# A change to a kernel

A Trainium2 kernel in raw Bass. Each change is traced through the code before it is run; then its result is given, and at the end why.

## The inputs

From the reference program:

~~~python
kernel_name = 'mk_gnn_ffn_d4_gnn_r16_c24d12'
~~~

The reference program's inputs, by name, type and shape:

~~~text
x: float32 [3125, 256]
src: int32 [53125]
dst: int32 [53125]
edge_attr_64: float32 [53125, 64]
edge_weight: float32 [53125]
L0_gnn_W: float32 [256, 256]
L0_gnn_b: float32 [256]
L0_gnn_a_src: float32 [1, 8, 32]
L0_gnn_a_trg: float32 [1, 8, 32]
L0_ffn_Wr: float32 [256, 8]
L0_ffn_br: float32 [8]
L0_ffn_W1: float32 [8, 256, 512]
L0_ffn_b1: float32 [8, 512]
L0_ffn_W2: float32 [8, 512, 256]
L0_ffn_b2: float32 [8, 256]
L0_ffn_gamma: float32 [256]
L0_ffn_beta: float32 [256]
L1_gnn_weight: float32 [256, 256]
L1_ffn_router_w1: float32 [256, 128]
L1_ffn_router_b1: float32 [128]
L1_ffn_router_w2: float32 [128, 6]
L1_ffn_router_b2: float32 [6]
L1_ffn_expert_w1: float32 [6, 256, 256]
L1_ffn_expert_b1: float32 [6, 256]
L1_ffn_expert_w2: float32 [6, 256, 256]
L1_ffn_expert_b2: float32 [6, 256]
L1_ffn_expert_w3: float32 [6, 256, 256]
L1_ffn_expert_b3: float32 [6, 256]
L2_gnn_W1: float32 [256, 256]
L2_gnn_b1: float32 [256]
L2_gnn_W2: float32 [256, 256]
L2_gnn_b2: float32 [256]
L2_gnn_W3: float32 [256, 256]
L2_gnn_b3: float32 [256]
L2_ffn_router_w: float32 [32, 256]
L2_ffn_router_b: float32 [32]
L2_ffn_W1: float32 [32, 256, 64]
L2_ffn_b1: float32 [32, 64]
L2_ffn_W2: float32 [32, 64, 256]
L2_ffn_b2: float32 [32, 256]
L3_gnn_W1: float32 [320, 256]
L3_gnn_b1: float32 [256]
L3_gnn_W2: float32 [256, 256]
L3_gnn_b2: float32 [256]
L3_gnn_Wg: float32 [320, 256]
L3_gnn_bg: float32 [256]
L3_gnn_gamma: float32 [256]
L3_gnn_beta: float32 [256]
L3_ffn_gamma: float32 [256]
L3_ffn_beta: float32 [256]
L3_ffn_Wr: float32 [256, 8]
L3_ffn_br: float32 [8]
L3_ffn_W1: float32 [8, 256, 512]
L3_ffn_b1: float32 [8, 512]
L3_ffn_W2: float32 [8, 512, 256]
L3_ffn_b2: float32 [8, 256]
~~~

## The kernel

This version passes the check below. Parts that the changes do not touch are left out, as marked.

~~~python
from contextlib import ExitStack
import concourse.bass as bass
from concourse import mybir
F32 = mybir.dt.float32
I32 = mybir.dt.int32
ALU = mybir.AluOpType
ACT = mybir.ActivationFunctionType
X = mybir.AxisListType.X
RMAX = bass.bass_isa.ReduceOp.max
P = 128
NT = 25
N = P * NT
REAL = 3125
LASTP = REAL - P * (NT - 1)
EC = 128
NCH = 416
ER = 4
D = 256
KD = D // 128
RING = 5
LOT = 8
# ... lines 22 to 30 left out
CW = N + 128
QUARTERS = ((0, 6), (6, 6), (12, 6), (18, 7))
CR = 8
CWID = 7 * P
ZC = CW // 8
# ... lines 36 to 39 left out
class Signal:
    def __init__(self, sem):
        self.sem = sem
        self.base = 0
    def at(self, n):
        return n + self.base
    def passed(self, n):
        self.base += n
class Signals:
    def __init__(self, sig):
        self.loaded = sig("loaded")
        self.chain = sig("chain")
        self.act_step = sig("act_step")
        self.pe_step = sig("pe_step")
        self.pool_step = sig("pool_step")
# ... lines 55 to 59 left out
        self.evicted = sig("evicted")
        self.xn_copied = sig("xn_copied")
        self.stored = sig("stored")
        self.used = sig("used")
        self.one_hot = sig("one_hot")
        self.agg_ready = sig("agg_ready")
# ... lines 66 to 70 left out
        self.y_ready = sig("y_ready")
        self.y_done = sig("y_done")
        self.pre_ready = sig("pre_ready")
        self.relu_done = sig("relu_done")
        self.gpre_done = sig("gpre_done")
        self.gate_done = sig("gate_done")
        self.core_ready = sig("core_ready")
        self.msg_done = sig("msg_done")
        self.edges_in = sig("edges_in")
        self.cleared = sig("cleared")
        self.runs_in = sig("runs_in")
        self.targets_stored = sig("targets_stored")
        self.sorted = sig("sorted")
        self.diagonal = sig("diagonal")
        self.var_ready = sig("var_ready")
# ... lines 86 to 91 stand in the diff
        self.steps = steps
        self.count = 0
    def mark(self, ins):
        self.count += 1
        ins.then_inc(self.steps.sem, 1)
    def wait(self):
        self.eng.wait_ge(self.steps.sem, self.steps.at(self.count))
class Carver:
    def __init__(self, flat):
        self.flat = flat
        self.used = 0
    def take(self, partitions, columns):
        self.used += columns
        return self.flat[0:partitions, self.used - columns:self.used]
def rounds(eng, count, body):
# ... lines 107 to 111 left out
def build_in(nc, io, out, ctx):
    def sb(name, shape, dt=F32, c=ctx):
        return c.enter_context(nc.sbuf_tensor(name, shape, dt))
    def sig(name):
        return Signal(ctx.enter_context(nc.semaphore(name)))
# ... lines 117 to 119 left out
    featT = sb("featT", [128, KD, N + EC])
    stage = sb("stage", [128, RING, 512])
    ident = sb("ident", [128, 128])
    iota = sb("iota", [EC, EC])
    ones = sb("ones", [128, 128])
    src_i = sb("src_i", [EC, NCH], I32)
    dloc = sb("dloc", [EC, NCH])
    ew = sb("ew", [EC, NCH])
    base_i = sb("base_i", [1, NCH // ER, ER], I32)
# ... lines 129 to 131 left out
    ps = ctx.enter_context(nc.psum_tensor("ps", [128, 8, 512], F32))
# ... lines 133 to 139 left out
    cell = sb("cell", [128, RUN], I32, early)
    times_seen = sb("times_seen", [128, RUN], F32, early)
    head = sb("head", [128, 1], F32, early)
# ... lines 143 to 149 left out
    reads = [0]
    def starts(eng, ns, m):
        reads[0] += 1
        regs = [eng.alloc_register(f"window{reads[0]}_{r}") for r in range(ER)]
        ns.load(regs, base_i[0:1, bass.ds(m, 1), :].rearrange("p a r -> p (a r)"))
        return [ns.snap(r, donate=True, min_val=0, max_val=N - 1) for r in regs]
    def dram(name, shape):
        return nc.dram_tensor(name, shape, F32).ap()
    t_att = dram("t_att", [N, AROW])
    t_tgt = dram("t_tgt", [N + EC, 2 * HEADS])
    t_row = dram("t_row", [N, D])
    t_dst = dram("t_dst", [128, RUN])
    t_cells = dram("t_cells", [N * CW + 128 * RUN, 1])
    t_count = t_cells[0:N * CW, :].rearrange("(s w) a -> s (w a)", w=CW)
# ... lines 164 to 183 left out
    def count_cells(dve):
        ch, c0 = g.sorted, sorted_by(len(merges))
# ... lines 186 to 188 left out
        dve.wait_ge(ch.sem, ch.at(c0))
        nc.vector.memset(again[:, 0:1], 0.0).then_inc(ch.sem, 1)
        nc.vector.memset(fresh[:, RUN - 1:RUN], 1.0).then_inc(ch.sem, 1)
        nc.vector.tensor_tensor(again[:, 1:RUN], found[:, 1:RUN], found[:, 0:RUN - 1], ALU.is_equal).then_inc(ch.sem, 1)
        nc.vector.tensor_tensor(fresh[:, 0:RUN - 1], found[:, 1:RUN], found[:, 0:RUN - 1], ALU.not_equal).then_inc(ch.sem, 1)
        dve.wait_ge(ch.sem, ch.at(c0 + 4))
        nc.vector.tensor_tensor_scan(times_seen[:], again, ones[:, 0:1].to_broadcast([128, RUN]), 0.0, ALU.mult, ALU.add).then_inc(ch.sem, 1)
        nc.vector.tensor_tensor(found, found, trash, ALU.subtract).then_inc(ch.sem, 1)
        dve.wait_ge(ch.sem, ch.at(c0 + 6))
        nc.vector.tensor_tensor(found, found, fresh, ALU.mult).then_inc(ch.sem, 1)
        dve.wait_ge(ch.sem, ch.at(c0 + 7))
        nc.vector.tensor_tensor(found, found, trash, ALU.add).then_inc(ch.sem, 1)
        dve.wait_ge(ch.sem, ch.at(c0 + 8))
# ... lines 202 to 214 left out
    def count_loops(dve, c0):
# ... lines 216 to 219 left out
        dve.wait_ge(ch.sem, ch.at(c0 + 1))
        nc.vector.tensor_scalar(near, number, 1.0 / (CW + 1), ROUND, ALU.mult, ALU.add).then_inc(ch.sem, 1)
        dve.wait_ge(ch.sem, ch.at(c0 + 2))
        nc.vector.tensor_scalar(near, near, ROUND, float(CW + 1), ALU.subtract, ALU.mult).then_inc(ch.sem, 1)
        dve.wait_ge(ch.sem, ch.at(c0 + 3))
        nc.vector.tensor_tensor(near, near, number, ALU.is_equal).then_inc(ch.sem, 1)
        dve.wait_ge(ch.sem, ch.at(c0 + 4))
        nc.vector.tensor_tensor(times_seen[:], times_seen[:], near, ALU.add).then_inc(ch.sem, 1)
    def write_loops(sp, first, tiles):
        with nc.allow_non_contiguous_dma(reason="one cell of each row"):
# ... lines 230 to 232 left out
        def _(pool):
            count_edges(pool, many)
    def normalize(tag, src, gamma=None, beta=None, to_xn=False, to_featT=False, table=None, scale=None, add_to_x=False, count=0):
        with ExitStack() as c:
            gb = sb(tag + "_gb", [P, 2, D], F32, c) if gamma is not None else None
            mean2, diff, m2, var, sd, rstd, mean = (small[:, k, :] for k in range(7))
            PRE = NT + 6
            PER = 2 if gamma is not None else 0
            LOT_STEPS = RING + 3
            with nc.Block() as block:
# ... lines 243 to 258 left out
                def _(dve):
# ... lines 260 to 272 left out
                    nc.vector.scalar_tensor_tensor(var, var, D / 4.0, m2, ALU.mult, ALU.add).then_inc(g.pool_step.sem, 1)
                    dve.wait_ge(g.pool_step.sem, g.pool_step.at(1))
                    nc.vector.tensor_scalar(var, var, 1.0 / D, EPS, ALU.mult, ALU.add).then_inc(ch.sem, 1)
                    dve.wait_ge(g.act_step.sem, g.act_step.at(1))
                    nc.vector.reciprocal(rstd, sd).then_inc(g.pool_step.sem, 1)
                    dve.wait_ge(g.pool_step.sem, g.pool_step.at(2))
                    if scale is not None:
                        nc.vector.tensor_tensor(rstd, rstd, scale[:], ALU.mult).then_inc(g.pool_step.sem, 1)
                        dve.wait_ge(g.pool_step.sem, g.pool_step.at(3))
# ... lines 282 to 304 left out
                    def add_lot(i, first):
                        c0 = PRE + LOT_STEPS * i
                        if not first:
                            dve.wait_ge(ch.sem, ch.at(c0))
# ... lines 309 to 313 left out
                        for q, op in ((0, ALU.mult), (1, ALU.add)):
                            dve.wait_ge(ch.sem, ch.at(c0 + RING + q))
                            nc.vector.tensor_tensor(lot, lot, gb[:, q:q + 1, :].to_broadcast([P, RING, D]), op).then_inc(ch.sem, 1)
                        dve.wait_ge(ch.sem, ch.at(c0 + RING + 2))
# ... lines 318 to 321 left out
                def _(act):
                    act.wait_ge(g.chain.sem, g.chain.at(PRE))
                    nc.scalar.activation(sd, var, ACT.Sqrt).then_inc(g.act_step.sem, 1)
                    def body(i, first):
                        for j in range(RING):
                            n = RING * i + j
                            if to_xn:
                                act.wait_ge(g.rows_ready.sem, g.rows_ready.at(n + 1))
                                nc.scalar.copy(xn[:, bass.ds(n, 1), :].rearrange("p a d -> p (a d)"), stage[0:P, j, 0:D]).then_inc(g.xn_copied.sem, 1)
                            if to_featT:
                                act.wait_ge(g.turned.sem, g.turned.at(n + 1))
                                nc.scalar.copy(featT[:, :, bass.ds(P * n, P)],
                                               ps[:, j, 0:KD * P].rearrange("p (k t) -> p k t", k=KD)).then_inc(g.evicted.sem, 1)
# ... lines 335 to 337 left out
                def _(pe):
                    def body(i, first):
                        for j in range(RING):
                            n = RING * i + j
                            pe.wait_ge(g.rows_ready.sem, g.rows_ready.at(n + 1))
                            if not first:
                                pe.wait_ge(g.evicted.sem, g.evicted.at(n - RING + 1))
# ... lines 345 to 382 left out
    def scales(dve, chain, i, done, offset=True, by=None):
# ... lines 384 to 411 left out
    def tiles(load, turn_weights, pe_ops, dve_ops, per, sp_rows=None, feat=featT, extra=False, count=0):
# ... lines 413 to 504 left out
    def begin(hst, own, shift, top, zeros, sums):
# ... lines 506 to 513 left out
        with ExitStack() as c:
# ... lines 515 to 521 left out
            part = sb("part", [128, 2], F32, c)
# ... lines 523 to 656 left out
                    act.dma_start(run_i[:, 1, :], io["dst_run"]).then_inc(g.runs_in.sem, 16)
# ... lines 658 to 744 left out
    def att_pass(own, hst, shift, top, sums, zeros):
        LOTS = AL
        with ExitStack() as c:
# ... lines 748 to 758 left out
            EB, AB, BANKS = 0, 2, 6
            t_flat = t_dst.rearrange("p r -> (p r)")
            with nc.Block() as block:
                @block.gpsimd
                def _(pool):
                    gathers(pool, t_att, rows, R, g.msg_done)
# ... lines 765 to 848 left out
                def _(act):
# ... lines 850 to 854 left out
                    def by_target(m, i, h, first):
# ... lines 856 to 861 left out
                        last.then_inc(g.evicted.sem, 1)
                        act.wait_ge(g.evicted.sem, g.evicted.at(m + 1))
                        nc.scalar.activation(lot, lot, ACT.Relu, bias=1.0, scale=-2.0).then_inc(g.turned.sem, 1)
                    def one_hots(m, i, h, first):
                        if not first:
                            act.wait_ge(g.agg_ready.sem, g.agg_ready.at(ER * (m - LOTS + 1)))
# ... lines 868 to 875 left out
                def _(pe):
# ... lines 877 to 884 left out
                    def products(m, i, h, first):
                        pe.wait_ge(g.one_hot.sem, g.one_hot.at(m + 1))
                        for j in range(ER):
# ... lines 888 to 894 left out
                            bank = AB + s % BANKS
                            for k in range(KD):
                                nc.tensor.matmul(ps[:, bank, k * EC:(k + 1) * EC], msg[:, s, k * 128:(k + 1) * 128], hot[:, s, :], start=True, stop=True)
                            nc.tensor.matmul(ps[0:EX, bank, KD * EC:KD * EC + EC], msg[:, s, D:D + EX], hot[:, s, :], start=True, stop=True).then_inc(g.agg_ready.sem, 1)
# ... lines 899 to 910 left out
    def edge_pass(tag, table, weight):
        with ExitStack() as c:
# ... lines 913 to 915 left out
            BANKS = 8
            with nc.Block() as block:
                @block.gpsimd
                def _(pool):
                    gathers(pool, table, rows, GR, g.agg_ready)
                @block.vector
                def _(dve):
                    nc.vector.memset(featT[:], 0.0).then_inc(g.added.sem, 1)
                    dve.wait_ge(g.added.sem, g.added.at(1))
                    def one_hots(m, i, h, first):
                        for j in range(ER):
                            nc.vector.tensor_scalar(hot[:, ER * h + j, :], iota[:], dloc[:, bass.ds(ER * m + j, 1)],
                                                    weight[:, bass.ds(ER * m + j, 1)], ALU.is_equal, ALU.mult).then_inc(g.one_hot.sem, 1)
                    def add(m, i, h, first):
                        for j, b in enumerate(starts(dve, nc.vector, m)):
                            n = ER * m + j
                            dve.wait_ge(g.agg_ready.sem, g.agg_ready.at(n + 1))
# ... lines 933 to 937 left out
                def _(pe):
                    def body(n, i, j, first):
# ... lines 940 to 946 left out
                        mm.then_inc(g.agg_ready.sem, 1)
# ... lines 948 to 964 left out
    def att_finish(sums, own, shift, top):
        with ExitStack() as c:
# ... lines 967 to 969 left out
            def use(dve, n, j, c0):
# ... lines 971 to 976 left out
                wait_chain(dve, c0 + 3)
                nc.vector.reciprocal(den[:, 1, :], den[:, 0, :]).then_inc(ch, 1)
                nc.vector.tensor_tensor(o[:, 1, :], o[:, 1, :], ps[0:P, j, 0:D], ALU.add).then_inc(ch, 1)
                wait_chain(dve, c0 + 5)
                nc.vector.tensor_tensor(o[:, 0, :].rearrange("p (h f) -> p f h", h=HEADS), by_head(o[:, 1, :]),
                                        den[:, 1, :].unsqueeze(1).to_broadcast([P, HF, HEADS]), ALU.mult).then_inc(ch, 1)
                wait_chain(dve, c0 + 6)
                nc.vector.tensor_tensor(tile_of(xres, n), tile_of(xres, n), o[:, 0, :], ALU.add).then_inc(ch, 1)
            flat = lambda t: t[:].rearrange("p t h -> p (t h)")
            with nc.Block() as block:
                @block.gpsimd
                def _(pool):
                    nc.gpsimd.partition_all_reduce(top[:, 1, 0:1], top[:, 0, 0:1], EC, RMAX).then_inc(g.pool_step.sem, 1)
                @block.vector
                def _(dve):
                    nc.vector.tensor_tensor(flat(own), flat(own), flat(shift), ALU.subtract).then_inc(g.chain.sem, 1)
                @block.scalar
                def _(act):
                    act.wait_ge(g.chain.sem, g.chain.at(1))
                    nc.scalar.activation(flat(own), flat(own), ACT.Exp)
                    act.wait_ge(g.pool_step.sem, g.pool_step.at(1))
                    nc.scalar.activation(flat(shift), flat(shift), ACT.Exp, bias=top[0:P, 1, 0:1], scale=-1.0).then_inc(g.act_step.sem, 1)
                @block.vector
                def _(dve):
                    dve.wait_ge(g.act_step.sem, g.act_step.at(1))
                    nc.vector.scalar_tensor_tensor(flat(shift), flat(shift), 1e-10, flat(own), ALU.mult, ALU.add)
# ... lines 1003 to 1006 left out
                def _(dve):
                    nc.vector.tensor_scalar(deg[:, 1, :], deg[:, 0, :], 1.0, None, ALU.add).then_inc(g.chain.sem, 1)
                    dve.wait_ge(g.act_step.sem, g.act_step.at(1))
                    nc.vector.reciprocal(dinv[:], deg[:, 0, :]).then_inc(g.chain.sem, 1)
                @block.scalar
                def _(act):
                    act.wait_ge(g.chain.sem, g.chain.at(1))
                    nc.scalar.activation(deg[:, 0, :], deg[:, 1, :], ACT.Sqrt).then_inc(g.act_step.sem, 1)
            g.chain.passed(2), g.act_step.passed(1)
    def finish_sums(rw1, rb1, rw2, rb2, rh, L, E, many):
        RH = 128
        AB, ABANKS, ZB, HB, LB = 0, 3, 3, 5, 7
        NL = 5
        AHEAD = 2 * RING
        with ExitStack() as c:
            w = sb("fs_w", [128, KD, D], F32, c)
            with nc.Block() as block:
                @block.gpsimd
                def _(pool):
                    count_edges(pool, many)
                @block.sync
                def _(sp):
                    sp.dma_start(w[:], halves(io["L1_gnn_weight"])).then_inc(g.loaded.sem, 16)
                    sp.dma_start(rw1[:], halves(io["L1_ffn_router_w1"])).then_inc(g.loaded.sem, 16)
                    sp.dma_start(rw2[:], io["L1_ffn_router_w2"]).then_inc(g.loaded.sem, 16)
                    sp.dma_start(rb2[:], io["L1_ffn_router_b2"].partition_broadcast(P)).then_inc(g.loaded.sem, 16)
                    with nc.allow_non_contiguous_dma(reason="128 numbers"):
                        sp.dma_start(rb1[:], io["L1_ffn_router_b1"].rearrange("(p a) -> p a", a=1)).then_inc(g.loaded.sem, 16)
                    store_rows(sp)
                @block.tensor
                def _(pe):
                    def weigh(t):
                        if t >= ABANKS:
                            pe.wait_ge(g.added.sem, g.added.at(t - ABANKS + 1))
                        for k in range(KD):
                            mm = nc.tensor.matmul(ps[:, AB + t % ABANKS, 0:D], featT[:, k, P * t:P * (t + 1)], w[:, k, :], start=(k == 0), stop=(k == KD - 1))
                        mm.then_inc(g.agg_ready.sem, 1)
                    def hidden(t):
                        pe.wait_ge(g.evicted.sem, g.evicted.at(t + 1))
                        if t >= 2:
                            pe.wait_ge(g.relu_done.sem, g.relu_done.at(t - 1))
                        for k in range(KD):
                            mm = nc.tensor.matmul(ps[:, HB + t % 2, 0:P], rw1[:, k, :], featT[:, k, P * t:P * (t + 1)], start=(k == 0), stop=(k == KD - 1))
                        mm.then_inc(g.hid_ready.sem, 1)
                    def logits(t):
                        pe.wait_ge(g.relu_done.sem, g.relu_done.at(t + 1))
# ... lines 1053 to 1066 left out
                def _(dve):
# ... lines 1068 to 1072 left out
                    for i in range(NLOT):
                        for t in lot_of(i):
                            dve.wait_ge(g.agg_ready.sem, g.agg_ready.at(t + 1))
# ... lines 1076 to 1085 left out
                def _(act):
                    def relu(t):
# ... lines 1088 to 1090 left out
                        nc.scalar.activation(rh[:, t % RING, :], ps[:, HB + t % 2, 0:P], ACT.Relu, bias=rb1[:]).then_inc(g.relu_done.sem, 1)
# ... lines 1092 to 1103 left out
        for s in (g.agg_ready, g.added, g.xn_copied, g.turned, g.evicted, g.hid_ready, g.relu_done, g.tile_ready):
            s.passed(NT)
        g.var_ready.passed(NLOT), g.sd_ready.passed(NLOT)
    def convolutions():
        LAYERS = 3
        NQ = len(QUARTERS)
        SP_LOT = 5
        LOADS = NT * NQ + NT // SP_LOT
        with ExitStack() as c:
            other = sb("cv_other", [P, NT, D], F32, c)
# ... lines 1114 to 1121 stand in the diff
                return feats[l % 2]
            def part(q, half):
                t0, nt = QUARTERS[q]
                wide = min(nt * P, REAL - t0 * P)
                cut = (0, (wide + 1) // 2, wide)
                return slice(cut[half], cut[half + 1])
            def bank(q, k, half):
                return 4 * (q % 2) + 2 * k + half
            def tile_bank(q, i):
# ... lines 1131 to 1146 stand in the diff
                            sp.wait_ge(g.used.sem, g.used.at(n - CR + 1))
                        sp.dma_start(dst, src).then_inc(wload[n % CR].sem, 16)
                    for l in range(LAYERS):
                        for q, (t0, nt) in enumerate(QUARTERS):
                            if q == 1:
# ... lines 1152 to 1164 stand in the diff
                        n = load_number(l, q, s)
                        pe.wait_ge(wload[n % CR].sem, wload[n % CR].at(16 * (n // CR + 1)))
                        if l > 0 and q == 0:
# ... lines 1168 to 1184 stand in the diff
                                for k in range(KD):
# ... lines 1186 to 1205 stand in the diff
                        pe.wait_ge(g.evicted.sem, g.evicted.at(4 * (NQ * l + q + 1)))
                        if i >= 4:
                            pe.wait_ge(g.chain.sem, g.chain.at(2 * (n - 4) + 1))
                        t = QUARTERS[q][0] + i
                        for k in range(KD):
                            mm = nc.tensor.matmul(ps[:, tile_bank(q, i), 0:D], featT[:, k, t * P:(t + 1) * P], w[:, l, k, :], start=(k == 0), stop=(k == KD - 1))
                        mm.then_inc(g.y_ready.sem, 1)
                    for l in range(LAYERS):
                        for q in range(NQ):
                            before = (l, q - 1) if q > 0 else (l - 1, NQ - 1)
                            begin = 14 if q == 1 else 8
                            for s in range(NT):
# ... lines 1218 to 1259 stand in the diff
                                if n >= 4:
                                    dve.wait_ge(g.chain.sem, g.chain.at(2 * (n - 4) + 2))
                                if i == 0 and q == 0:
                                    dve.wait_ge(g.loaded.sem, g.loaded.at(32 * (l + 1)))
                                nc.vector.scalar_tensor_tensor(h[:, n % 4, :], ps[:, tile_bank(q, i), 0:D], dinv[:, t:t + 1], b[:, l, :], ALU.mult, ALU.add).then_inc(g.chain.sem, 1)
                                dve.wait_ge(g.chain.sem, g.chain.at(2 * n + 1))
                                if l < LAYERS - 1:
                                    nc.vector.tensor_scalar(source(l + 1)[:, t, :], h[:, n % 4, :], 0.0, dinv[:, t:t + 1], ALU.max, ALU.mult).then_inc(g.chain.sem, 1)
                                else:
                                    nc.vector.tensor_tensor(xres[:, t, :], xres[:, t, :], h[:, n % 4, :], ALU.add).then_inc(g.chain.sem, 1)
# ... lines 1270 to 1277 stand in the diff
            y = sb("cp_y", [P, YR, RING, D], F32, c)
            w = sb("cp_w", [128, KD, 2 * D], F32, c)
            b = sb("cp_b", [P, 2 * D], F32, c)
            h = sb("cp_h", [P, RING, 2 * D], F32, c)
            ZB, HB, HBANKS = 0, 2, 6
            NL = 4
            with nc.Block() as block:
                @block.gpsimd
                def _(pool):
                    for t in range(NT):
                        nc.gpsimd.indirect_dma_start(out=y[:, t // RING, t % RING, :], out_offset=None, in_=t_slot,
                                                     in_offset=bass.IndirectOffsetOnAxis(ap=place[:, 0, t:t + 1], axis=0)).then_inc(gath[t // RING].sem, 16)
                @block.sync
                def _(sp):
                    sp.dma_start(w[:, :, 0:D], halves(io["L3_gnn_W1"][0:D, :])).then_inc(g.loaded.sem, 16)
                    sp.dma_start(w[:, :, D:2 * D], halves(io["L3_gnn_Wg"][0:D, :])).then_inc(g.loaded.sem, 16)
                    sp.dma_start(b[:, 0:D], io["L3_gnn_b1"].partition_broadcast(P)).then_inc(g.loaded.sem, 16)
                    sp.dma_start(b[:, D:2 * D], io["L3_gnn_bg"].partition_broadcast(P)).then_inc(g.loaded.sem, 16)
                    for t in range(NT):
                        sp.wait_ge(g.hid_done.sem, g.hid_done.at(t + 1))
                        sp.dma_start(t_edge[P * t:P * (t + 1), :], h[:, t % RING, :]).then_inc(store[t % RING].sem, 16)
                    for j in range(RING):
                        sp.wait_ge(store[j].sem, store[j].at(16 * NLOT))
                @block.tensor
                def _(pe):
                    def project(t):
                        pe.wait_ge(g.evicted.sem, g.evicted.at(t + 1))
                        if t >= HBANKS:
                            pe.wait_ge(g.hid_done.sem, g.hid_done.at(t - HBANKS + 1))
                        for k in range(KD):
                            mm = nc.tensor.matmul(ps[:, HB + t % HBANKS, :], featT[:, k, P * t:P * (t + 1)], w[:, k, :], start=(k == 0), stop=(k == KD - 1))
# ... lines 1309 to 1316 left out
                def _(dve):
# ... lines 1318 to 1323 left out
                    for i in range(NLOT):
                        dve.wait_ge(gath[i].sem, gath[i].at(16 * RING))
                        for j, t in enumerate(lot_of(i)):
                            nc.vector.scalar_tensor_tensor(xres[:, t, :], y[:, i % YR, j, :], 0.0, xres[:, t, :], ALU.max, ALU.add).then_inc(g.used.sem, 1)
                        dve.wait_ge(g.used.sem, g.used.at(RING * (i + 1)))
# ... lines 1329 to 1339 left out
                def _(act):
                    for i in range(NLOT):
                        deviation(act, i, i)
                        for t in lot_of(i):
                            row_of(act, t, lambda t: xres[:, t, :], i)
                            if t >= 1:
                                turned_row(act, t - 1, ZB)
                    turned_row(act, NT - 1, ZB)
        g.chain.passed(marked.pop()), g.loaded.passed(16 * NL), g.used.passed(NT), g.hid_done.passed(NT), g.hid_ready.passed(NT)
        g.xn_copied.passed(NT), g.turned.passed(NT), g.evicted.passed(NT), g.var_ready.passed(NLOT), g.sd_ready.passed(NLOT), g.scaled.passed(NLOT)
# ... lines 1350 to 1353 left out
    def edge_gated(gb, gcol, bcol, wr, br):
        DE = 64
        GE = 2 * ER
        with ExitStack() as c:
# ... lines 1358 to 1369 left out
            with nc.Block() as block:
                @block.gpsimd
                def _(pool):
                    def offset(n):
                        t = (n - 2 * GE) // GE
                        if n % GE or not 0 <= t < NT:
                            return
                        if t == 0:
                            pool.wait_ge(g.experts_in.sem, g.experts_in.at(16 * NF))
                        nc.gpsimd.tensor_tensor(xres[:, t, :], xres[:, t, :], gb[:, 1, :], ALU.add)
                    gathers(pool, t_edge, rows, GE, g.gpre_done, beside=offset)
# ... lines 1381 to 1403 left out
                def _(pe):
# ... lines 1405 to 1423 left out
                    def core(n, i, j, first):
                        pe.wait_ge(g.relu_done.sem, g.relu_done.at(n + 1))
                        for k in range(KD):
                            mm = nc.tensor.matmul(ps[:, j, 0:D], rT[:, j, k, :], w2[:, k, :], start=(k == 0), stop=(k == KD - 1))
                        mm.then_inc(g.core_ready.sem, 1)
                    def agg(n, i, j, first):
# ... lines 1430 to 1434 left out
                        mm.then_inc(g.agg_ready.sem, 1)
                    steps(pe, NCH, GE, [(1, core), (3, turn_pre), (0, agg), (4, attr_products)])
                @block.scalar
                def _(act):
                    def relu(n, i, j, first):
                        act.wait_ge(g.tile_ready.sem, g.tile_ready.at(n + 1))
                        if not first:
                            act.wait_ge(g.core_ready.sem, g.core_ready.at(n - GE + 1))
                        nc.scalar.activation(rT[:, j], ps[:, j, 0:KD * EC].rearrange("p (k t) -> p k t", k=KD), ACT.Relu).then_inc(g.relu_done.sem, 1)
                    def gate(n, i, j, first):
                        act.wait_ge(g.gpre_done.sem, g.gpre_done.at(n + 1))
                        nc.scalar.activation(pre[:, j, D:2 * D], pre[:, j, D:2 * D], ACT.Sigmoid).then_inc(g.gate_done.sem, 1)
                    def one_hots(n, i, j, first):
                        if not first:
                            act.wait_ge(g.agg_ready.sem, g.agg_ready.at(n - GE + 1))
# ... lines 1450 to 1457 left out
                def _(dve):
                    nc.vector.memset(featT[:, :, N:N + EC], 0.0).then_inc(g.added.sem, 1)
# ... lines 1460 to 1468 left out
                    def biased(n, i, j, first):
                        dve.wait_ge(g.core_ready.sem, g.core_ready.at(n + 1))
                        if not first:
                            dve.wait_ge(g.agg_ready.sem, g.agg_ready.at(n - GE + 1))
                        nc.vector.tensor_tensor(msg[:, j, :], ps[:, j, 0:D], b2[:], ALU.add).then_inc(g.msg_done.sem, 1)
                    def gated(n, i, j, first):
                        s = j
                        dve.wait_ge(g.msg_done.sem, g.msg_done.at(2 * n + 1))
                        dve.wait_ge(g.gate_done.sem, g.gate_done.at(n + 1))
                        nc.vector.tensor_tensor(msg[:, s, :], msg[:, s, :], pre[:, s, D:2 * D], ALU.mult).then_inc(g.msg_done.sem, 1)
                    def add(n, i, j, first):
# ... lines 1480 to 1482 left out
                        dve.wait_ge(g.agg_ready.sem, g.agg_ready.at(n + 1))
# ... lines 1484 to 1494 left out
    def finish_gated(gb, gcol, bcol, wr, br, L, E):
        with ExitStack() as c:
            part = sb("fg_part", [P, RING, D], F32, c)
            ZB, LB = 5, 7
            with nc.Block() as block:
                @block.sync
                def _(sp):
                    store_rows(sp)
                @block.tensor
                def _(pe):
# ... lines 1505 to 1510 left out
                    def logits(t):
                        pe.wait_ge(g.evicted.sem, g.evicted.at(t + 1))
# ... lines 1513 to 1523 left out
                    logits(NT - 1).then_inc(g.y_ready.sem, 1)
# ... lines 1525 to 1633 left out
            def _(act):
                for at, ap in marks:
                    act.wait_ge(ch.sem, ch.at(at))
                    nc.scalar.activation(ap, ap, ACT.Exp).then_inc(g.act_step.sem, 1)
# ... lines 1638 to 1644 left out
            def _(sp):
                sp.dma_start(w, halves(io["L2_ffn_router_w"])).then_inc(g.loaded.sem, 16)
                sp.dma_start(bias, io["L2_ffn_router_b"].partition_broadcast(P)).then_inc(g.loaded.sem, 16)
                store_rows(sp)
# ... lines 1649 to 1685 left out
            def _(act):
                deviation(act, 0, 0)
                for i in range(NLOT):
                    if i + 1 < NLOT:
                        deviation(act, i + 1, i + 1)
                    for t in lot_of(i):
                        turned_row(act, t, ZB)
# ... lines 1693 to 1788 left out
                def _(sp):
                    with nc.allow_non_contiguous_dma(reason="bias columns"):
                        for d, s in loads:
                            sp.dma_start(d, s).then_inc(g.experts_in.sem, 16)
                    for s in store:
                        sp.wait_ge(s.sem, s.at(16 * NLOT))
                @block.gpsimd
                def _(pool):
                    count_edges(pool, many)
# ... lines 1798 to 1882 left out
    def expert_tiles(E, TS, take_row, put_row, expert, leads, LD, hidden, last, every=0, affine=None, wake=0):
# ... lines 1884 to 1896 left out
        def tile_experts(eng, ns, l):
            known = []
            def of(n, j):
                if j == leads[l]:
                    reads[0] += 1
                    regs = [eng.alloc_register(f"expert{reads[0]}_{r}") for r in range(LOT)]
# ... lines 1903 to 1911 left out
        with nc.Block() as block:
# ... lines 1913 to 1936 left out
            def _(sp):
                def weights_in(l):
                    expert_of = tile_experts(sp, nc.sync, l)
                    def f(n, i, j, first):
                        e = expert_of(n, j)
                        if not (first and j < R):
                            sp.wait_ge(product[l].sem, product[l].at(n - R + 1))
                        sp.dma_start(w[l][:, j % R], hidden[l][1][bass.ds(e, 1)].rearrange("e (k p) f -> p (e k) f", p=128)).then_inc(wload[R * l + j % R].sem, 16)
                    return f
                steps(sp, TS, RI, [(leads[l], weights_in(l)) for l in range(NH)])
            @block.tensor
            def _(pe):
# ... lines 1949 to 1958 left out
                def multiply(l):
                    wide = hidden[l][0]
# ... lines 1961 to 1985 left out
            def _(act):
# ... lines 1987 to 1991 left out
                def rectify(l):
                    wide, column, func = hidden[l][0], hidden[l][2], hidden[l][3]
# ... lines 1994 to 2012 left out
            def _(dve):
# ... lines 2014 to 2021 left out
                def rectify(l):
                    wide, column = hidden[l][0], hidden[l][2]
# ... lines 2024 to 2052 left out
    def load_back(sp, y, picks, lots=range(NLOT)):
# ... lines 2054 to 2073 left out
            def _(sp):
                load_back(sp, y, 2)
                for i in range(NLOT):
                    sp.wait_ge(g.used.sem, g.used.at(2 * RING * (i + 1)))
                    sp.dma_start(result[i * RING * P:(i + 1) * RING * P, :].rearrange("(t p) d -> p t d", p=P), xres[:, RING * i:RING * (i + 1), :]).then_inc(g.loaded.sem, 16)
                sp.wait_ge(g.loaded.sem, g.loaded.at(16 * NLOT))
            @block.vector
            def _(dve):
                for i in range(NLOT):
                    add_back(dve, i, y, pw)
# ... lines 2084 to 2089 left out
                def _(pool):
                    count_edges(pool, RUN)
                @block.sync
                def _(sp):
                    load_back(sp, y, 2)
                @block.vector
                def _(dve):
                    chain = Chain(dve, g.chain)
                    for i in range(NLOT):
                        add_back(dve, i, y, pw)
                        dve.wait_ge(g.used.sem, g.used.at(2 * RING * (i + 1)))
                        moments(chain, i, lambda t: xres[:, t, :])
                        scales(dve, chain, i, i, by=dinv)
                    marked.append(chain.count)
                @block.scalar
                def _(act):
                    for i in range(NLOT):
                        deviation(act, i, i)
                        for t in lot_of(i):
                            row_of(act, t, lambda t: xres[:, t, :], i)
# ... lines 2110 to 2131 left out
                def _(sp):
                    sp.dma_start(wr[:], halves(io["L0_ffn_Wr"])).then_inc(g.loaded.sem, 16)
                    sp.dma_start(br[:], io["L0_ffn_br"].partition_broadcast(P)).then_inc(g.loaded.sem, 16)
                @block.vector
                def _(dve):
                    nc.vector.tensor_reduce(mean[:, :, P:P + 1], featT[:, :, 0:REAL], X, ALU.add).then_inc(g.chain.sem, 1)
                    wait_chain(dve, 1)
                    nc.vector.tensor_scalar(mean[:, :, P:P + 1], mean[:, :, P:P + 1], 1.0 / REAL, None, ALU.mult).then_inc(g.chain.sem, 1)
                    wait_chain(dve, 2)
                    nc.vector.tensor_copy(mean[:, :, 0:P], mean[:, :, P:P + 1].to_broadcast([128, KD, P])).then_inc(g.chain.sem, 1)
                    dve.wait_ge(g.turned.sem, g.turned.at(1))
                    nc.vector.tensor_tensor(L[:, 0, :], ps[0:P, 0, 0:E], br[:], ALU.add).then_inc(g.chain.sem, 1)
                @block.tensor
                def _(pe):
                    pe.wait_ge(g.loaded.sem, g.loaded.at(32))
                    pe.wait_ge(g.chain.sem, g.chain.at(3))
                    for k in range(KD):
                        mm = nc.tensor.matmul(ps[0:P, 0, 0:E], mean[:, k, 0:P], wr[:, k, :], start=(k == 0), stop=(k == KD - 1))
                    mm.then_inc(g.turned.sem, 1)
# ... lines 2151 to 2155 left out
                def _(sp):
                    for j in range(2):
                        r = nc.sync.value_load(pick[0:1, j:j + 1], min_val=0, max_val=E - 1)
                        sp.dma_start(w1[:, j], io["L0_ffn_W1"][bass.ds(r, 1)].rearrange("e (k p) f -> p (e k) f", p=128)).then_inc(wload[j].sem, 16)
                        sp.dma_start(w2[:, j], io["L0_ffn_W2"][bass.ds(r, 1)].rearrange("e (k p) f -> p (e k) f", p=128)).then_inc(wload[j].sem, 16)
                        sp.dma_start(b1rows[:, j, :], io["L0_ffn_b1"][bass.ds(r, 1)].rearrange("e (f p) -> (e f) p", p=128)).then_inc(wload[j].sem, 16)
                        sp.dma_start(b2[:, j, :], io["L0_ffn_b2"][bass.ds(r, 1)].rearrange("e d -> (e d)").partition_broadcast(P)).then_inc(wload[j].sem, 16)
                @block.tensor
                def _(pe):
                    for j in range(2):
                        pe.wait_ge(wload[j].sem, wload[j].at(64))
                        mm = nc.tensor.transpose(ps[:, 0, 4 * j:4 * j + 4], b1rows[:, j, :], ident[0:4, 0:4])
                    mm.then_inc(g.turned.sem, 1)
                @block.vector
                def _(dve):
                    dve.wait_ge(g.turned.sem, g.turned.at(1))
                    nc.vector.tensor_copy(b1[:].rearrange("p e f -> p (e f)"), ps[:, 0, 0:8])
                    nc.vector.tensor_scalar(bias[:], b2[:, 0, :], pw[:, 0, :], None, ALU.mult).then_inc(g.chain.sem, 1)
                    wait_chain(dve, 1)
                    nc.vector.scalar_tensor_tensor(bias[:], b2[:, 1, :], pw[:, 1, :], bias[:], ALU.mult, ALU.add)
                    for j in range(2):
                        nc.vector.tensor_scalar(w2[:, j], w2[:, j], pw[:, j, :], None, ALU.mult)
# ... lines 2178 to 2183 left out
    def ffn1():
        E, RH = 6, 128
        TS = 2 * NT + E - 1
        with ExitStack() as c:
# ... lines 2188 to 2209 left out
            column = lambda b: lambda e, k: b[:, bass.ds(e, 1), k]
# ... lines 2211 to 2309 left out
    arrays, io = {}, {}
# ... lines 2311 to 2324 left out
        io[name] = nc.dram_tensor("in_" + name, a.shape, _mybir.dt.from_np(a.dtype), kind="ExternalInput").ap()
# ... lines 2326 to 2333 left out
~~~

## The check

Each version is built for the chip and then run in the instruction-level simulator with its race detector on. The run must end, and the outputs must be finite and agree with the reference within bounds. A version can fail by a data race, a semaphore race, a deadlock, NaN or inf, wrong values, a read of memory that it has not written, or a refusal by the build. The simulator fills memory that was never written with NaN and refuses most reads of bytes that still belong to an earlier tile. The race detector takes semaphore waits and drains, with what follows from them, as order. Queue order serves between TensorE's matmuls and transposes, except in the row-tile case below; on another engine it does not order a compute instruction's write after an earlier compute instruction's read, whatever the distance. It also counts as data races, when nothing orders them, two engines on one PSUM bank and 32-partition quadrant, reads included; two matmuls from different row tiles of one tiling mode into one bank and quadrant; and two Pool instructions in which different Q7 cores both read or both write the same 16 partitions, the cores being counted from each operand's start partition. A wait on an engine's compute instruction covers its earlier compute instructions. Most reads of SBUF or PSUM bytes last written under another tensor's name are refused, padding included.

## Change 1, to the kernel above

~~~diff
--- before.py
+++ after.py
@@ -86,6 +86,10 @@
         self.sd_ready = sig("sd_ready")
         self.scaled = sig("scaled")
         self.experts_in = sig("experts_in")
+        self.heads_in = sig("heads_in")
+        self.table_clear = sig("table_clear")
+        self.head_added = sig("head_added")
+        self.shared_kept = sig("shared_kept")
 class Chain:
     def __init__(self, eng, steps):
         self.eng = eng
@@ -1114,8 +1118,8 @@
             cells = sb("cv_cells", [128, CR, CWID], F32, c)
             w = sb("cv_w", [128, LAYERS, KD, D], F32, c)
             b = sb("cv_b", [P, LAYERS, D], F32, c)
-            own_head = sb("cv_head", [128, N], F32, c)
-            shared = sb("cv_shared", [128, 2, D], F32, c)
+            heads = sb("cv_heads", [1, 128 // ER, ER], I32, c)
+            shared = sb("cv_shared", [128, KD, 128], F32, c)
             h = sb("cv_h", [P, 4, D], F32, c)
             feats = (xn, other)
             def source(l):
@@ -1131,16 +1135,29 @@
                 return 4 * (q % 2) + i % 4
             def tile_number(l, q, i):
                 return NT * l + QUARTERS[q][0] + i
-            def part_number(l, q, k, half):
-                return 4 * (NQ * l + q) + 2 * k + half
+            SHARED_AT = NT - 4
+            def head_columns(eng, ns, m):
+                reads[0] += 1
+                regs = [eng.alloc_register(f"head{reads[0]}_{r}") for r in range(ER)]
+                ns.load(regs, heads[0:1, bass.ds(m, 1), :].rearrange("p a r -> p (a r)"))
+                return [ns.snap(r, donate=True, min_val=0, max_val=REAL) for r in regs]
             def load_number(l, q, s):
-                return LOADS * l + NT * q + (NT // SP_LOT if q > 0 else 0) + s
+                if q == 0:
+                    return LOADS * l + s + (NT // SP_LOT if s >= SHARED_AT else 0)
+                return LOADS * l + NT * q + NT // SP_LOT + s
+            def shared_load_number(l, m):
+                return LOADS * l + SHARED_AT + m
             with nc.Block() as block:
                 @block.gpsimd
                 def _(pool):
-                    nc.gpsimd.iota(own_head[:], [[1, N]], base=0, channel_multiplier=0, allow_small_or_imprecise_dtypes=True).then_inc(g.pool_step.sem, 1)
+                    for l in range(LAYERS):
+                        if l > 0:
+                            pool.wait_ge(g.y_ready.sem, g.y_ready.at(NT * l))
+                        nc.gpsimd.memset(featT[:, :, 0:N], 0.0).then_inc(g.table_clear.sem, 1)
                 @block.sync
                 def _(sp):
+                    with nc.allow_non_contiguous_dma(reason="128 numbers"):
+                        sp.dma_start(heads[:].rearrange("a m r -> a (m r)"), io["dst_run"][:, 0:1].rearrange("p a -> a p")).then_inc(g.heads_in.sem, 16)
                     sp.wait_ge(counted.sem, counted.at(16 * RUN))
                     def load(n, dst, src):
                         if n >= CR:
@@ -1152,13 +1169,12 @@
                                 sp.dma_start(w[:, l], halves(io[f"L2_gnn_W{l + 1}"])).then_inc(g.loaded.sem, 16)
                                 sp.dma_start(b[:, l, :], io[f"L2_gnn_b{l + 1}"].partition_broadcast(P)).then_inc(g.loaded.sem, 16)
                             for s in range(NT):
+                                for m in range(NT // SP_LOT if q == 0 and s == SHARED_AT else 0):
+                                    n = shared_load_number(l, m)
+                                    load(n, cells[:, n % CR, 0:SP_LOT * 128].rearrange("p (s r) -> p s r", s=SP_LOT),
+                                         t_count[SP_LOT * m * P:SP_LOT * (m + 1) * P, N:CW].rearrange("(s p) r -> p s r", p=P))
                                 n = load_number(l, q, s)
                                 load(n, cells[:, n % CR, 0:nt * P], t_count[s * P:(s + 1) * P, t0 * P:(t0 + nt) * P])
-                            if q == 0:
-                                for m in range(NT // SP_LOT):
-                                    n = load_number(l, 0, NT + m)
-                                    load(n, cells[:, n % CR, 0:SP_LOT * 128].rearrange("p (s r) -> p s r", s=SP_LOT),
-                                         t_count[SP_LOT * m * P:SP_LOT * (m + 1) * P, N:CW].rearrange("(s p) r -> p s r", p=P))
                 @block.tensor
                 def _(pe):
                     def products(l, q, s):
@@ -1168,17 +1184,17 @@
                             pe.wait_ge(g.chain.sem, g.chain.at(2 * (NT * (l - 1) + s + 1)))
                         for k in range(KD):
                             for half in range(2):
-                                if q == 1 and s == 0 and bank(q, k, half) == 7:
-                                    pe.wait_ge(g.relu_done.sem, g.relu_done.at(2 * l + 2))
+                                if q == 1 and s == 0 and k == 0 and half == 0:
+                                    pe.wait_ge(g.shared_kept.sem, g.shared_kept.at(l + 1))
                                 at = part(q, half)
                                 mm = nc.tensor.matmul(ps[:, bank(q, k, half), 0:at.stop - at.start], source(l)[:, s, k * 128:(k + 1) * 128],
-                                                      cells[:, n % CR, at], start=(s == 0), stop=False)
+                                                      cells[:, n % CR, at], start=(s == 0), stop=(s == NT - 1))
                         mm.then_inc(g.used.sem, 1)
                     def shared_products(l):
                         if l > 0:
                             pe.wait_ge(g.chain.sem, g.chain.at(2 * tile_number(l - 1, NQ - 1, QUARTERS[NQ - 1][1] - 1) + 1))
                         for m in range(NT // SP_LOT):
-                            n = load_number(l, 0, NT + m)
+                            n = shared_load_number(l, m)
                             pe.wait_ge(wload[n % CR].sem, wload[n % CR].at(16 * (n // CR + 1)))
                             for r in range(SP_LOT):
                                 s = SP_LOT * m + r
@@ -1186,20 +1202,6 @@
                                     mm = nc.tensor.matmul(ps[:, 4 + k, 0:128], source(l)[:, s, k * 128:(k + 1) * 128],
                                                           cells[:, n % CR, r * 128:(r + 1) * 128], start=(s == 0), stop=(s == NT - 1))
                             mm.then_inc(g.used.sem, 1)
-                    def shared_turned(l):
-                        pe.wait_ge(g.relu_done.sem, g.relu_done.at(2 * l + 1))
-                        for k in range(KD):
-                            mm = nc.tensor.transpose(ps[:, 7, k * 128:(k + 1) * 128], shared[:, 0, k * 128:(k + 1) * 128], ident[:])
-                        mm.then_inc(g.core_ready.sem, 1)
-                    def close(l, q):
-                        c0 = QUARTERS[q][0] * P
-                        if l == 0 and q == 0:
-                            pe.wait_ge(g.gate_done.sem, g.gate_done.at(2))
-                        for k in range(KD):
-                            for half in range(2):
-                                at = part(q, half)
-                                nc.tensor.matmul(ps[:, bank(q, k, half), 0:at.stop - at.start], shared[:, 1, k * 128:(k + 1) * 128],
-                                                 own_head[:, c0 + at.start:c0 + at.stop], start=False, stop=True).then_inc(g.agg_ready.sem, 1)
                     def weigh(l, q, i):
                         n = tile_number(l, q, i)
                         pe.wait_ge(g.loaded.sem, g.loaded.at(32 * (l + 1)))
@@ -1218,42 +1220,46 @@
                                 if s == 0 and (l, q) != (0, 0) and (l, q) != (0, 1):
                                     bl, bq = (l, q - 2) if q > 1 else (l - 1, NQ + q - 2)
                                     pe.wait_ge(g.chain.sem, g.chain.at(2 * tile_number(bl, bq, QUARTERS[bq][1] - 1) + 1))
+                                if q == 0 and s == SHARED_AT:
+                                    shared_products(l)
                                 products(l, q, s)
-                                if q == 1 and s == 5:
-                                    close(l, 0)
                                 i = s - begin
                                 if before[0] >= 0 and 0 <= i < QUARTERS[before[1]][1]:
                                     weigh(before[0], before[1], i)
-                            if q == 0:
-                                shared_products(l)
-                                shared_turned(l)
-                            else:
-                                close(l, q)
                     for i in range(QUARTERS[NQ - 1][1]):
                         weigh(LAYERS - 1, NQ - 1, i)
                 @block.scalar
                 def _(act):
+                    for l in range(LAYERS):
+                        act.wait_ge(g.used.sem, g.used.at(shared_load_number(l, NT // SP_LOT - 1) + 1))
+                        if l > 0:
+                            act.wait_ge(g.head_added.sem, g.head_added.at(128 * l))
+                        nc.scalar.copy(shared[:], ps[:, 4:6, 0:128]).then_inc(g.shared_kept.sem, 1)
+                @block.vector
+                def _(dve):
+                    def add_heads(l):
+                        dve.wait_ge(g.table_clear.sem, g.table_clear.at(l + 1))
+                        dve.wait_ge(g.shared_kept.sem, g.shared_kept.at(l + 1))
+                        for m in range(128 // ER):
+                            for r, column in enumerate(head_columns(dve, nc.vector, m)):
+                                p = ER * m + r
+                                dve.wait_ge(g.head_added.sem, g.head_added.at(128 * l + p))
+                                at = featT[:, :, bass.ds(column, 1)]
+                                nc.vector.tensor_tensor(at, at, shared[:, :, p:p + 1], ALU.add).then_inc(g.head_added.sem, 1)
+                        dve.wait_ge(g.head_added.sem, g.head_added.at(128 * (l + 1)))
                     def keep(l, q):
                         c0 = QUARTERS[q][0] * P
+                        dve.wait_ge(g.used.sem, g.used.at(load_number(l, q, NT - 1) + 1))
                         for k in range(KD):
                             for half in range(2):
                                 at = part(q, half)
-                                act.wait_ge(g.agg_ready.sem, g.agg_ready.at(part_number(l, q, k, half) + 1))
-                                nc.scalar.copy(featT[:, k, c0 + at.start:c0 + at.stop], ps[:, bank(q, k, half), 0:at.stop - at.start]).then_inc(g.evicted.sem, 1)
+                                wide = featT[:, k, c0 + at.start:c0 + at.stop]
+                                nc.vector.tensor_tensor(wide, wide, ps[:, bank(q, k, half), 0:at.stop - at.start], ALU.add).then_inc(g.evicted.sem, 1)
+                    dve.wait_ge(g.heads_in.sem, g.heads_in.at(16))
                     for l in range(LAYERS):
-                        act.wait_ge(g.used.sem, g.used.at(load_number(l, 0, NT + NT // SP_LOT - 1) + 1))
-                        nc.scalar.copy(shared[:, 0, :].rearrange("p (k r) -> p k r", k=KD), ps[:, 4:6, 0:128]).then_inc(g.relu_done.sem, 1)
-                        act.wait_ge(g.core_ready.sem, g.core_ready.at(l + 1))
-                        nc.scalar.copy(shared[:, 1, :].rearrange("p (k f) -> p k f", k=KD), ps[:, 7, 0:KD * 128].rearrange("p (k f) -> p k f", k=KD)).then_inc(g.relu_done.sem, 1)
-                        for q in range(NQ):
+                        add_heads(l)
+                        for q, (t0, nt) in enumerate(QUARTERS):
                             keep(l, q)
-                @block.vector
-                def _(dve):
-                    nc.vector.memset(featT[:, :, REAL:N], 0.0).then_inc(g.gate_done.sem, 1)
-                    dve.wait_ge(g.pool_step.sem, g.pool_step.at(1))
-                    nc.vector.tensor_scalar(own_head[:], own_head[:], head[:], None, ALU.is_equal).then_inc(g.gate_done.sem, 1)
-                    for l in range(LAYERS):
-                        for q, (t0, nt) in enumerate(QUARTERS):
                             for i in range(nt):
                                 n, t = tile_number(l, q, i), t0 + i
                                 dve.wait_ge(g.y_ready.sem, g.y_ready.at(n + 1))
@@ -1270,8 +1276,8 @@
         for n, sem in enumerate(wload):
             sem.passed(16 * ((LOADS * LAYERS - n + CR - 1) // CR))
         g.used.passed(LOADS * LAYERS), g.loaded.passed(32 * LAYERS)
-        g.pool_step.passed(1), g.gate_done.passed(2), g.core_ready.passed(LAYERS), g.relu_done.passed(2 * LAYERS)
-        g.agg_ready.passed(4 * NQ * LAYERS), g.evicted.passed(4 * NQ * LAYERS)
+        g.heads_in.passed(16), g.table_clear.passed(LAYERS), g.shared_kept.passed(LAYERS), g.head_added.passed(128 * LAYERS)
+        g.evicted.passed(4 * NQ * LAYERS)
         g.y_ready.passed(NT * LAYERS), g.chain.passed(2 * NT * LAYERS)
     def collect_and_project(place):
         with ExitStack() as c:
~~~

### Trace

**Step 1, the hunks in order.**
- Signals: four new semaphores, `heads_in`, `table_clear`, `head_added`, `shared_kept`.
- Tiles: `own_head` [128, 3200] F32 goes. `heads` [1, 32, 4] I32 comes. `shared` becomes [128, 2, 128].
- Numbering: `part_number` goes. `SHARED_AT` = 21. `load_number` and `shared_load_number` set the order of the `cells` ring.
- Pool: iota is replaced by one memset of `featT[:, :, 0:N]` per layer.
- SP: a DMA fills `heads`. The five shared loads move from after s=24 to before s=21 of quarter 0.
- PE `products`: stop at s=24. The `relu_done` wait becomes a `shared_kept` wait.
- `shared_products`: new load number. `shared_turned` and `close` go.
- PE driver: `shared_products(l)` is called before `products(l, 0, 21)`.
- ACT: one copy of banks 4 and 5 into `shared` per layer.
- DVE: `add_heads`, then `keep` adds PSUM into `featT`.
- End: the `passed` totals change.

**Step 2, space and operands.** `own_head` frees 12800 bytes per partition, `heads` costs 512, and `shared` falls from 2048 to 1024, so SBUF shrinks. `keep` has one PSUM input and one SBUF input with an SBUF output; the Trainium skill allows VectorE at most one tensor input from PSUM, so it is legal. The Pool memset touches SBUF only. `add_heads` has two SBUF inputs, both from partition 0, so they share a quadrant.

**Step 3, heads.** Who writes `heads` before the first read? The SP DMA increments `heads_in` by 16, and DVE runs `dve.wait_ge(g.heads_in.sem, g.heads_in.at(16))` ahead of `add_heads(0)`. Both views are [1, 128]. The register bound 3125 stays inside `featT`, which has 3328 columns. There are 32 × 3 calls with four registers each, 384 names on DVE. The register allocator is not printed, so this stays a small open risk of a build refusal.

**Step 4, ring numbering.** LOADS = 100 + 5 = 105. In layer 0, s=0..20 take n=0..20, the shared loads take 21..25, s=21..24 take 26..29, and quarter 1 starts at 25+5 = 30. SP issues in that order and PE consumes in that order. A shared load writes 640 of 896 columns in its slot. `load` waits for `used` at n-8+1, which is the slot's previous reader. Per layer there are still 105 increments of `used`. This closes.

**Step 5, ACT copy.** ACT waits for `used` at 105l + 25 + 1. For l=0 that is 26: 21 products and five shared lots, so the last shared lot is complete. PE next writes banks 0 to 3 (s=21..24), while ACT reads banks 4 and 5, so the banks are disjoint. At q=1, s=0, PE waits for `shared_kept` at l+1 before touching bank 4. For l=1 ACT also waits for `head_added` at 128, so `shared` is not replaced while DVE reads it. Closed.

**Step 6, clearing featT.** For l=1 Pool waits for `y_ready` at 25, the last `weigh` of layer 0. Each `weigh` waited for `evicted`, so earlier DVE writes and PE reads are all behind it. DVE waits for `table_clear` at l+1 before adding. Padding columns 3125..3199 are zeroed in the same memset and reach PE through `evicted`. Closed.

**Step 7, add_heads and keep.** Head p waits for `head_added` at 128l + p, so two equal columns accumulate in turn. At the end 128(l+1) is awaited before `keep`. `keep(0,0)` waits for `used` at 29+1 = 30, meaning all products of quarter 0. Quarter 1 waits for 30+24+1 = 55. `weigh(0,0,0)` at q=1, s=14 waits for `evicted` at 4, so bank 0 is free of DVE reads. Quarter 3's `evicted` target in layer 2 is 48, matching 4·4·3.

**Step 8, can it deadlock?** For l=1, `weigh(0,3,i)` runs at s=8..14 of quarter 0, so `y_ready` reaches 25 before s=21. DVE finishes layer 0's tiles before `add_heads(1)`, and PE's shared products need only those tiles. ACT needs `used` from PE and `head_added` from the previous layer. There is no cycle.

**Step 9, what do the moved shared products read?** For l=1, m=4, r=4 they read `source(l)[:, s, k * 128:(k + 1) * 128]` with s=24. Who orders the write of that tile?

DVE writes it in layer 0 with `nc.vector.tensor_scalar(source(l + 1)[:, t, :], ...)`, the second chain increment of tile n=24, which brings `chain` to 2·24+2 = 50. The first increment, bringing 49, belongs to the `scalar_tensor_tensor` that reads PSUM into `h`.

`shared_products(1)` waits for `g.chain.at(2 * tile_number(l - 1, NQ - 1, QUARTERS[NQ - 1][1] - 1) + 1)`. That tile number is 18+6 = 24, so the wait is for 49. It proves the PSUM read of tile 24 and the source writes through tile 23, but not the source write of tile 24.

Did an earlier PE wait supply 50? `products(1, 0, s)` waits for 2·(s+1). The last one before the call is s=20, giving 42. In the old order `products(1, 0, 24)` waited for 50 before `shared_products(1)`, which made 49 enough. Now 50 is awaited only afterwards.

**Step 10, another path to 50?** The `wload` wait comes from SP DMAs, which wait for `counted` and for `used`, the latter incremented by PE. `weigh(0,3,6)` at s=14 waits for `loaded`, `evicted`, and `chain` at 2·(24-4)+1 = 41. Between s=15 and s=20 there are only the `wload` and `chain` waits. `shared_kept` is not awaited before q=1. Nothing carries the increment to 50. The matmuls before s=24 in `shared_products` give time, not order, and queue order on PE says nothing about DVE. The same gap recurs for l=2: the wait is 99, the write needs 100, and s=20 gave only 92.

The bytes are `other[:, 24, :]` for l=1: written on DVE and read by PE with no semaphore path. Layer 0 is clean, since its `source` is `xn` from before the block.

**Step 11, weighing.** The unordered write and read at layers 1 and 2 exists on every schedule, because no wait implies 50. It is a data race even where timing lets the right values through. The register count is the only fault that could come earlier, and the printed lines do not show it to be one. The forecast is a data race on tile 24 of the source rows between DVE and PE, first at layer 1.

Verdict before the run: it fails with a data race (chance of passing: 5 in 100).

### Result

The version failed with a data race.

~~~text
RaceCondition: Single-core race (core 0)
READ(cv_other) without proper synchronization with prior op WRITE(cv_other) which is DVE instruction #3563, but this READ is only synchronized with DVE instructions through #3562.
Prior Instruction I-35114 : DVE TensorScalarPtr wait:S[chain]>=1079 out=[dt.float32@cv_other_set+6144:[[6400, 128], [1, 256]]] in=[dt.float32@cv_h_set:[[1024, 128], [1, 256]], 0, dt.float32@dinv_set+24:[[25, 128], [1, 1]]] op0=AluOpType.max reverse0=False op1=AluOpType.mult reverse1=False apply_transpose=False is_tensor_scalar_addr=False is_scalar_tensor_tensor=False is_tensor_tensor_scan=False negate_second_output=False  update:S[chain]++1
Current Instruction I-32948 :  PE Matmult out=[dt.float32@ps_set+2048:[[4096, 128], [1, 128]]] in=[dt.float32@cv_cells_set+2304:[[7168, 128], [1, 128]], dt.float32@cv_other_set+6144:[[6400, 128], [1, 128]]] start_tensor_calc=False stop_tensor_calc=True tile_size=(128, 128) tile_position=(0, 0) 
~~~

## Trying a fix

Steps 9 and 10 found this. DVE #3563 is the write of `other[:, 24, :]`, offset 6144 = 24·256, which brings layer 0's `chain` to 50. The matmul into `ps` at 2048, bank 4, reads that tile after a wait for 49, which covers only #3562. The wait must ask for 50, and for 100 at l=2.

~~~diff
--- before.py
+++ after.py
@@ -1193,5 +1193,5 @@
                     def shared_products(l):
                         if l > 0:
-                            pe.wait_ge(g.chain.sem, g.chain.at(2 * tile_number(l - 1, NQ - 1, QUARTERS[NQ - 1][1] - 1) + 1))
+                            pe.wait_ge(g.chain.sem, g.chain.at(2 * tile_number(l - 1, NQ - 1, QUARTERS[NQ - 1][1] - 1) + 2))
                         for m in range(NT // SP_LOT):
                             n = shared_load_number(l, m)
~~~

A wait for 50 or 100 covers the last source write, and with it every earlier one, before the shared products read them. DVE reaches that count from the last `weigh` at s=14, with no need of the shared products, so no cycle arises. The other PE waits with `+ 1` guard PSUM reads only. The remaining risk is a later fault hidden by this one, such as the sums in `featT` or a later block's use of `relu_done`; it looks small. Chance of passing: 85 in 100.

The patched version passed the check.

The run confirms that the `+ 2` wait supplies the missing order in layers 1 and 2, and that no later fault fails the check; the patched version was not run on a chip. The patch cures the fault. It asks for one more chain increment, which the read of tile 24 needs, and keeps the shared products at `SHARED_AT`. The matmuls of s=0..23 now wait for that increment too, though they do not read tile 24; a wait placed just before the matmuls of s=24 would also order the read.

## Why change 1 failed

The deciding rule is the check's: only semaphore waits and drains, with what follows from them, order two engines. The Trainium skill's architecture overview also calls unsynchronized access to the same memory a real hazard.

Before the change the same short wait was harmless, because `products(1, 0, 24)` stood ahead of it on PE and had already waited for 50.

On a chip the order is equally absent. PE does 48 matmuls of s=0..23 before this read, so stale data is unlikely (not run).

The trace in hindsight. Step 9 decided it, by comparing the wait for 49 with the write at 50 and by finding only 42 from s=20. Step 10 ruled out the other paths: 41 from `weigh`, and 92 against 100 for l=2. Both steps hold, as do the load numbers 21..25 of step 4 and the `used` target 26 of step 5. Step 3 left the register allocator open; the build did reach the simulator, and the patched version passes with the same registers, so that doubt is settled for the build. The trace named no second fault, and the passing run showed none.

To carry over. When a block of reads moves ahead of other instructions on its engine, list the waits those instructions made and recount whether the waits that still stand ahead of each read, the block's own among them, reach the last write it reads, not just the preceding increment of the same tile.
